# A change to a kernel

A Trainium2 kernel in raw Bass. Each change is traced through the code before it is run; then its result is given, and at the end why.

## The inputs

From the reference program:

~~~python
kernel_name = 'mk_xattn_ffn_d1_seqx_r4_10a197'
~~~

The reference program's inputs, by name, type and shape:

~~~text
x: float32 [16, 112, 256]
ctx_1024: float32 [16, 375, 256]
L0_xattn_w_sim: float32 [768]
L0_xattn_b_sim: float32 [1]
L0_xattn_W_qv: float32 [1024, 256]
L0_xattn_b_qv: float32 [256]
L0_ffn_ln1_w: float32 [4, 256]
L0_ffn_ln2_w: float32 [4, 256]
L0_ffn_wq: float32 [4, 256, 1024]
L0_ffn_wk: float32 [4, 256, 256]
L0_ffn_wv: float32 [4, 256, 256]
L0_ffn_wo: float32 [4, 1024, 256]
L0_ffn_wr: float32 [4, 256, 8]
L0_ffn_wg: float32 [4, 8, 256, 512]
L0_ffn_wu: float32 [4, 8, 256, 512]
L0_ffn_wd: float32 [4, 8, 512, 256]
~~~

## The kernel

This version passes the check below. Parts that the changes do not touch are left out, as marked.

~~~python
from contextlib import ExitStack
import concourse.bass as bass
from concourse import mybir
ALU = mybir.AluOpType
ACT = mybir.ActivationFunctionType
AX_X = mybir.AxisListType.X
F32 = mybir.dt.float32
BF16 = mybir.dt.bfloat16
U32 = mybir.dt.uint32
I32 = mybir.dt.int32
B, S, D = 16, 112, 256
CTX = 375
# ... lines 13 to 16 left out
KD = D // 128
# ... lines 18 to 24 left out
SLOT = 128
DECS = 5
PARTS = ((0, 9), (9, 13), (13, 16))
NPART = len(PARTS)
PN = max(z - a for a, z in PARTS)
WHOLE = -(-(PARTS[0][1] * S * TOPK - E * (SLOT - 1)) // SLOT)
NT = B * S * TOPK // SLOT + E - 1
TILES = ((NT + 1) // 2, NT // 2)
FIRST = PARTS[0][1] * S * TOPK // SLOT + E
NK = NT - E
MA = PARTS[0][1] * S // SLOT
MORE = [-(-(z - PARTS[0][1]) * S // SLOT) for a, z in PARTS]
HROWS = NT * SLOT
# ... lines 38 to 60 left out
def constants():
# ... lines 62 to 75 left out
    c[:, C_M:C_M + MA] = SLOT * (1 + np.arange(MA))
    c[:, C_T:C_T + NK] = np.arange(NK)
    c[:, C_G:C_G + E] = SLOT * (WHOLE + np.arange(E))
# ... lines 79 to 88 left out
        self.engine, self.sem, self.base, self.n = engine, sem, base, 0
# ... lines 90 to 93 left out
def xattn_ffn(nc, x, ctx_1024, w_sim, b_sim, W_qv, b_qv, ln1_w, ln2_w, wq, wk, wv, wo, wr, wg, wu, wd, const, out):
    with ExitStack() as stack:
# ... lines 96 to 107 left out
        at = [0]
        def part(width, p=128):
            at[0] += width
            assert at[0] <= 24576
            return arena[0:p, at[0] - width:at[0]]
# ... lines 113 to 153 left out
        y_late = [arena[0:S, i * TOPK * D:(i + 1) * TOPK * D].rearrange("p (k d) -> p k d", k=TOPK) for i in range(B - PARTS[0][1])]
        xeT = [sb(f"xeT{u}", [128, KD, SLOT]) for u in range(2)]
# ... lines 156 to 179 left out
        at[0] = 0
        route = sb("route", [S, (4 * PN * TOPK + 1) * E + PN * TOPK])
        def route_part(width):
            at[0] += width
            return route[:, at[0] - width:at[0]]
# ... lines 185 to 187 left out
        oh_b = [sb(f"oh_b{h}", [S, (z - a) * TOPK + 2, E], BF16) for h, (a, z) in enumerate(PARTS)]
# ... lines 189 to 212 left out
        ps = stack.enter_context(nc.psum_tensor("ps", [128, 8, 512], F32))
# ... lines 214 to 225 left out
        late = [sem(f"late{b}") for b in range(PARTS[0][1], B)]
# ... lines 227 to 240 left out
        m_tx, m_g, m_u, m_th, m_dn, moe_done = (sem(n) for n in ("m_tx", "m_g", "m_u", "m_th", "m_dn", "moe_done"))
        m_xT, m_tanh, m_hT = (sem(n) for n in ("m_xT", "m_tanh", "m_hT"))
# ... lines 243 to 262 left out
        def _(sp):
# ... lines 264 to 325 left out
            def layer_io(l, last):
# ... lines 327 to 332 left out
                def load_tile(T, u, peeled=False):
# ... lines 334 to 336 left out
                    sp.dma_start(xe[u], sorted_x[bass.ds((NT - 1) * SLOT - T * SLOT, SLOT), :]).then_inc(ld_xe[u], 16)
                def store_tile(T, u):
                    sp.wait_ge(m_y, l * NT + T + 1)
                    sp.dma_start(sorted_y[bass.ds(T * SLOT, SLOT), :], ye[u]).then_inc(st_ye[u], 16)
# ... lines 341 to 371 left out
                sp.wait_ge(scattered[0], (l + 1) * 16 * PARTS[0][1] * TOPK)
# ... lines 373 to 412 left out
        def _(pool):
# ... lines 414 to 421 left out
            def norm_factors(out, var, at=0):
                width = var.shape[-1]
                alone(pool)
                eps(pool.tensor_scalar(g_tmp[:, at:at + width], var, EPS, None, ALU.add))
                return pool.tensor_tensor(out, g_tmp[:, at:at + width], cst[0:S, C_H:C_H + width], ALU.pow)
# ... lines 427 to 434 left out
                    pool.wait_ge(p_done, b - 3)
                pool.tensor_tensor(ehT[:, b % 4, :, :], encT[:, b % 8, :, :], hqT[:, b % 4, :, :], ALU.mult).then_inc(eh_ready, 1)
            def add_bias(b):
                if b == 0:
                    pool.wait_ge(ld_wq, 32)
                pool.tensor_tensor(res[:, b, :], x_sb[:, b, 0:D], bqv, ALU.add).then_inc(xb_ready, 1)
            def arrange_weights(n):
                pool.wait_ge(ld_raw, n * 16 * 2)
                alone(pool)
                for k in range(KD):
                    for h in range(2):
                        for a in range(2):
                            for p in range(2):
                                src = raw[:, k, 0:NH * HD].rearrange("x (p j i h a d) -> x p h a i j d", p=2, j=2, i=4, h=2, a=2)[:, p, h, a]
                                dst = wqk_s[:, k, 2 + 4 * p:6 + 4 * p, :].rearrange("x i (j a h d) -> x h a i j d", j=2, a=2, h=2)[:, h, a]
                                pool.tensor_copy(dst, src)
                            src = raw[:, k, NH * HD:(NH + NKV) * HD].rearrange("x (p j h a d) -> x h a p j d", p=2, j=2, h=2, a=2)[:, h, a]
                            dst = wqk_s[:, k, 0:2, :].rearrange("x p (j a h d) -> x h a p j d", j=2, a=2, h=2)[:, h, a]
                            last = pool.tensor_copy(dst, src)
                last.then_inc(aw_ready, 1)
            def gather(l, b):
                if b >= 2:
                    pool.wait_ge(d_yr, l * B + b - 1)
                alone(pool)
                for k in range(TOPK):
                    pool.indirect_dma_start(
                        out=y_in[:, b % 2, k, :], out_offset=None,
                        in_=sorted_y[0:FIRST * SLOT, :] if b < PARTS[0][1] else sorted_y,
                        in_offset=bass.IndirectOffsetOnAxis(ap=pos[:, b, k:k + 1], axis=0)).then_inc(gathered[b % 2], 16)
            def in_factors(l, g):
                pool.wait_ge(a_sq1, l * B + 2 * g + 2)
                c = g % 2 * 2
                norm_factors(r1[:, c:c + 2], ms1[:, c:c + 2], c).then_inc(g_r1, 1)
            def out_factors(l, h):
                a, z = PARTS[h]
                pool.wait_ge(a_sq2, l * B + z)
                norm_factors(r2[:, 0:z - a], ms2[:, a:z], GB).then_inc(g_r2, 1)
            def add_rotated(l, g, m):
                pool.wait_ge(d_rope, l * 40 + g * LOADS + m + 1)
                q = q_flat[g % 2][:, (m - 1) * GN:m * GN]
                pool.tensor_tensor(q, q, rope[m % 2][:, :], ALU.add).then_inc(g_rope, 1)
            def stored(l, tiles):
                for u in range(2):
                    pool.wait_ge(st_ye[u], (l - 1) * 16 * TILES[u] + (tiles + 1 - u) // 2 * 16 + 16)
            SOONER = (3, 7)
            def attention(l):
                for b in range(B):
                    g, odd = b // 2, b % 2
                    if odd and g + 2 < NP:
                        in_factors(l, g + 2)
                    if l and b + LEAD + 1 < B:
                        if b + LEAD + 1 == PARTS[0][1]:
                            stored(l, NT)
                        gather(l, b + LEAD + 1)
                    if g + 1 < NP:
                        for m in (2, 3, 4) if odd else (1,):
                            if b == RANK_STEP + 2:
# ... lines 492 to 499 stand in the diff
            def scatter_row(h, b, k):
                pool.indirect_dma_start(
                    out=sorted_x if h == 0 else sorted_x[0:HROWS - WHOLE * SLOT, :],
                    out_offset=bass.IndirectOffsetOnAxis(ap=pos_x[:, b, k:k + 1], axis=0),
                    in_=x_sb[:, b, :], in_offset=None).then_inc(scattered[min(h, 1)], 16)
            def scatter(h, b):
                for k in range(TOPK):
                    scatter_row(h, b, k)
            def scatter_first(l, a, z):
                if a == 0:
                    pool.wait_ge(d_pos, l * NPART + 1)
                    alone(pool)
# ... lines 512 to 518 stand in the diff
                    alone(pool)
                    for b in range(*PARTS[h]):
                        scatter(h, b)
                pool.wait_ge(scattered[1], (l + 1) * 16 * (B - PARTS[0][1]) * TOPK)
                for u in range(2):
                    pool.wait_ge(m_r, l * NT + WHOLE + u - 1)
                    row = (NT - 1 - WHOLE - u) * SLOT
                    pool.dma_start(xe[u], sorted_x[row:row + SLOT, :]).then_inc(ld_late[u], 16)
            def ahead(l):
                stored(l, FIRST)
                for b in range(4):
                    gather(l, b)
                in_factors(l, 0)
                gather(l, 4)
                gather(l, 5)
                in_factors(l, 1)
                for m in range(1, LOADS):
                    add_rotated(l, 0, m)
            pool.wait_ge(ld_const, 16)
            for i in range(-4, B + 4):
                if 0 <= i + 3 < B:
                    row_factors(i + 3, 0)
                if 0 <= i - 4 < B:
                    row_factors(i - 4, 1)
                if 0 <= i - 1 < B:
                    product(i - 1)
                    add_bias(i - 1)
                if 0 < i - HEAD_STEP < LOADS:
                    if i - HEAD_STEP > 1:
                        add_rotated(0, 0, i - HEAD_STEP - 1)
                if i == HEAD_STEP - 2:
                    in_factors(0, 0)
                if i == HEAD_STEP + 2:
                    in_factors(0, 1)
                if i == HEAD_STEP + LOADS:
                    add_rotated(0, 0, LOADS - 1)
                if ZERO_FROM <= i < B:
                    n = i - ZERO_FROM
                    pool.dma_start(sorted_x[rows * n:rows * n + rows, :].rearrange("(r p) d -> p r d", p=ZP), zero).then_inc(st_zero, 16)
                if i == HEAD_STEP - 4:
                    arrange_weights(1)
            for l in range(L - 1):
                attention(l)
                move_rows(l)
                arrange_weights(l + 2)
                ahead(l + 1)
            attention(L - 1)
            move_rows(L - 1)
            stored(L, FIRST)
            for b in range(PARTS[0][1]):
                gather(L, b)
            stored(L, NT)
            for b in range(PARTS[0][1], B):
                i = b - PARTS[0][1]
                for k in range(TOPK):
                    pool.indirect_dma_start(
                        out=y_late[i][:, k, :], out_offset=None, in_=sorted_y,
                        in_offset=bass.IndirectOffsetOnAxis(ap=pos[:, b, k:k + 1], axis=0)).then_inc(late[i], 16)
        @block.tensor
        def _(pe):
# ... lines 579 to 646 left out
            def norm_turn(l, g, k, bank, at):
                if k == 0:
                    pe.wait_ge(a_xn1, l * B + 2 * g + 2)
                for u in range(2):
                    last = pe.transpose(ps[:, bank, at + u * S:at + u * S + S],
                                        xn1[:, u, :].rearrange("p (m k) -> p k m", k=KD)[:, k], ident[0:S, 0:S])
                last.then_inc(p_t1, 1)
            def heads_of(l, g, m, bank):
                for x in range(2):
                    n = 2 * m + x
                    for k in range(KD):
                        last = pe.matmul(ps[:, bank, x * TN:x * TN + TN], wqk_s[:, k, n, :], xnT[:, g % 2, k, :],
                                         start=(k == 0), stop=(k == KD - 1))
                last.then_inc(p_qk, 1)
            def values(l, g, bank):
                for u in range(2):
                    for k in range(KD):
                        last = pe.matmul(ps[0:S, bank, u * D:u * D + NKV * HD], xnT[:, g % 2, k, u * S:u * S + S],
# ... lines 665 to 675 left out
                        js = slice(64 * j, 64 * j + 64)
                        pe.matmul(out(j)[:, :, k0:k1], causal_b[js, part, :], bc(rows_b[js, part, k0:k1], 1, [64, 4, k1 - k0]),
                                  start=(part == 0), stop=False)
                for i in range(4):
                    for j in range(2):
                        js = slice(64 * j, 64 * j + 64)
                        last = pe.matmul(out(j)[:, i, :], qT[g % 2][js, 4 * p + i, u * S:u * S + S],
                                         keys[g % 2][js, p, u * S:u * S + S], start=False, stop=(i == 3))
                last.then_inc(p_sc, 1)
            def layer(l, last_layer):
                def turn_probs(b, unit):
                    p, j = unit // 2, unit % 2
                    if j == 0:
                        pe.wait_ge(d_norm, l * 32 + 2 * b + p + 1)
                    if unit >= 2:
                        pe.wait_ge(a_pt, l * 64 + b * 4 + unit - 1)
                    for i in range(4):
                        last = pe.transpose(ps[0:S, 4 + j, i * S:i * S + S], prob[:, p * 8 + j * 4 + i, :], ident[0:S, 0:S])
                    last.then_inc(p_pt, 1)
                def weigh(b):
                    if b:
                        pe.wait_ge(d_wo, l * B + b)
                        pe.wait_ge(d_lg, l * B + b)
                    for unit in range(4):
                        p, j = unit // 2, unit % 2
                        pe.wait_ge(a_pt, l * 64 + b * 4 + 2 * p + 2)
                        last = pe.matmul(ps[64 * j:64 * j + 64, 6 + p, 0:GN], v_s[:, b % 4, unit * HD:unit * HD + HD],
                                         probT[:, unit, :], start=True, stop=True)
                        if j == 1:
                            last.then_inc(p_ot, 1)
                def turn_x(b):
                    pe.wait_ge(d_wo, l * B + b + 1)
                    for k in range(KD):
                        last = pe.transpose(ps[:, 7, k * S:k * S + S],
                                            x_sb[:, b, 0:D].rearrange("p (m k) -> p k m", k=KD)[:, k], ident[0:S, 0:S])
                    last.then_inc(p_t2, 1)
                def route_logits(b):
                    pe.wait_ge(a_t2, l * B + b + 1)
                    for k in range(KD):
                        last = pe.matmul(ps[0:S, 7, TN:TN + E], x2T[:, k, :], wr_l[:, k, :],
                                         start=(k == 0), stop=(k == KD - 1))
                    last.then_inc(p_lg, 1)
                def out_project(b, p):
                    pe.wait_ge(a_ot, l * 32 + 2 * b + p + 1)
                    for i in range(4):
                        last = pe.matmul(ps[0:S, 6, 0:D], oT[:, p, i * S:i * S + S], wo_s[:, 4 * p + i, :],
                                         start=(p == 0 and i == 0), stop=(p == 1 and i == 3))
                    if p:
                        last.then_inc(p_wo, 1)
                def count_rows(h, bank):
                    pe.wait_ge(d_oh, l * NPART + h + 1)
                    N = (PARTS[h][1] - PARTS[h][0]) * TOPK
                    out_w = (N + 1) * E
                    hot = oh_b[h][:, :, :].rearrange("p a e -> p (a e)")
                    pe.matmul(ps[0:S, bank, RANKS:RANKS + out_w], ones_b[:, :], hot[:, 0:out_w], start=True, stop=False)
                    for n in range(2, N + 1):
                        pe.matmul(ps[0:S, bank, RANKS + n * E:RANKS + out_w], ones_b[:, :], hot[:, E:E + out_w - n * E],
                                  start=False, stop=False)
                    pe.matmul(ps[0:S, bank, RANKS:RANKS + out_w], low_b[:, :], hot[:, E:E + out_w], start=False, stop=True).then_inc(p_rt, 1)
                wr_l = wr_s[:, bass.ds(l, 1), :, :].rearrange("p a k e -> p (a k) e")
                def turn_tile(T, u, n, bank=5, at=0):
                    if isinstance(T, int) and WHOLE <= T < WHOLE + 2:
                        pe.wait_ge(ld_late[u], (l + 1) * 16)
                    else:
                        late_one = 0 if isinstance(T, int) and T < WHOLE else 1
                        pe.wait_ge(ld_xe[u], (l * (TILES[u] - 1) - late_one) * 16 + n * 16)
                    if not (isinstance(T, int) and T < 2):
                        pe.wait_ge(m_xT, l * NT + T)
                    for k in range(KD):
                        last = pe.transpose(ps[:, bank, at + k * SLOT:at + k * SLOT + SLOT],
                                            xe[u][:, 0:D].rearrange("p (m k) -> p k m", k=KD)[:, k], ident)
                    last.then_inc(m_tx, 1)
                def up(T, u, e, w, bank, done):
                    for k in range(KD):
                        last = pe.matmul(ps[:, bank, :], xeT[u][:, k, :], w[:, bass.ds(e * 1024 + k * 512, 512)],
                                         start=(k == 0), stop=(k == KD - 1))
                    last.then_inc(done, 1)
                def turn_hidden(T):
                    n = l * (EARLY + 1) + min(T, EARLY)
                    pe.wait_ge(m_h, l * NT + T + 1)
                    if T:
                        pe.wait_ge(m_hT, n)
                    for c in range(4):
                        last = pe.transpose(ps[:, 4, c * SLOT:c * SLOT + SLOT],
                                            hid.rearrange("p (h m w) -> p h w m", h=2, w=2)[:, c // 2, c % 2], ident)
                    last.then_inc(m_th, 1)
                def down(T, u, n, e):
                    if n is None:
                        pe.wait_ge(m_hT, l * (EARLY + 1) + min(T, EARLY) + 1)
                        rows = hidT
                    else:
                        pe.wait_ge(ld_hid[u], l * HID * 16 + n * 16)
                        rows = hidG[u].rearrange("p (h t w) -> p h w t", h=2, w=2)
                    if not (isinstance(T, int) and T == 0):
                        pe.wait_ge(m_y, l * NT + T)
                    for c in range(4):
                        chunk = rows[:, c, :] if n is None else rows[:, c // 2, c % 2, :]
                        last = pe.matmul(ps[:, 6, u * D:u * D + D], chunk, wd_s[:, bass.ds(e * 1024 + c * D, D)],
                                         start=(c == 0), stop=(c == 3))
                    last.then_inc(m_dn, 1)
                def expert_of(T):
                    return pe.value_load(tile_e[0:1, bass.ds(T, 1)], min_val=0, max_val=E - 1)
                def early_turns(T):
                    n = l + 1
                    if T == AHEAD + 3:
                        pe.wait_ge(d_rt, l * NPART + NPART)
                        for k in range(KD):
                            norm_turn(n, 0, k, 7, k * TN)
                    if T == AHEAD + 7:
                        norm_turn(n, 1, 0, 5, 256)
                    if T == AHEAD + 8:
                        pe.wait_ge(a_t1, n * B + 3)
                        norm_turn(n, 1, 1, 5, 256)
                def early_heads(T):
                    n, m = l + 1, T - AHEAD - 3
                    if m == 0:
                        pe.wait_ge(aw_ready, n + 1)
                        pe.wait_ge(a_t1, n * B + 2)
                    if 0 < m < LOADS:
                        pe.wait_ge(d_rope, n * 40 + m)
                    if 0 <= m < LOADS:
                        heads_of(n, 0, m, 7)
                def iteration(b):
                    g, odd = b // 2, b % 2
                    more = g + 1 < NP
                    if b:
                        if odd and more and b > 1:
                            pe.wait_ge(d_rope, l * 40 + (g + 1) * LOADS + 1)
                        if not odd:
                            pe.wait_ge(d_rope, l * 40 + g * LOADS + LOADS - 1)
                        if b == B - 1:
                            pe.wait_ge(m_xT, l * NT + 2)
                        scores(l, b, 0)
                        if b == B - 2:
                            out_project(b - 1, 0)
                        if odd and more:
                            pe.wait_ge(d_rope, l * 40 + (g + 1) * LOADS + 2)
                        if b == RANK_STEP + 1:
                            pe.wait_ge(d_rt, l * NPART + 1)
                        if b == MID_STEP + 1:
                            pe.wait_ge(d_rt, l * NPART + 2)
                        scores(l, b, 1)
                        if b == 1:
                            pe.wait_ge(ld_wo, (l + 1) * 16 * 4)
                        if b == B - 1:
                            pe.wait_ge(ld_mw, (l + 1) * 16 * 3 * E)
                            pe.wait_ge(d_te, l * 2 + 1)
                            e0, e1 = expert_of(0), expert_of(1)
                        if b != B - 2:
                            out_project(b - 1, 0)
                        out_project(b - 1, 1)
                    if b == 0:
                        pe.wait_ge(ld_wv, (l + 1) * 16)
                        values(l, 0, 7)
                        pe.wait_ge(a_exp, l * 32 + 1)
                        pe.wait_ge(a_t1, l * B + 4)
                        heads_of(l, 1, 0, 2)
                    else:
                        pe.wait_ge(a_exp, l * 32 + 2 * b + 1)
                        if not odd:
                            if more:
                                values(l, g, 0)
                        elif more:
                            heads_of(l, g + 1, 2, 0)
                        else:
                            up(0, 0, e0, wg_s, 0, m_g)
                    turn_probs(b, 0)
                    turn_probs(b, 1)
                    if b:
                        turn_x(b - 1)
                    if more:
                        if not odd:
                            pe.wait_ge(a_exp, l * 32 + 2 * b + 1)
                            pe.wait_ge(a_t1, l * B + 2 * (g + 1) + 2)
                        heads_of(l, g + 1, 3 if odd else 0 if b else 1, 1 if b else 3)
                    elif odd:
# ... lines 852 to 861 stand in the diff
                        pe.wait_ge(a_exp, l * 32 + 2 * b + 2)
                        if b:
                            heads_of(l, g + 1, 4 if odd else 1, 2)
                    else:
                        pe.wait_ge(a_exp, l * 32 + 2 * b + 2)
                        if odd:
                            up(1, 1, e1, wg_s, 2, m_g)
                    if b == RANK_STEP:
                        count_rows(0, 3)
                    if b == MID_STEP:
                        count_rows(1, 3)
                    if b == 0:
                        pe.wait_ge(moe_done, l + 1)
                    if not odd:
                        pe.wait_ge(a_v, l * NP + g + 1)
                    if odd and g + 2 < NP:
                        pe.wait_ge(a_pt, l * 64 + b * 4 + 3)
                        for k in range(KD):
                            norm_turn(l, g + 2, k, 4, k * TN)
                    weigh(b)
                def tile(T, u, n, first=False, early=False, end=False, count=False):
                    e = expert_of(T)
                    if not first:
                        pe.wait_ge(m_xT, l * NT + T + 1)
                        pe.wait_ge(m_h, l * NT + T - 1)
                        up(T, u, e, wg_s, 2 * u, m_g)
                        if isinstance(T, int) and T <= EARLY:
                            turn_hidden(T - 1)
                        if isinstance(T, int) and T == EARLY + 1:
                            turn_tile(T + 1, 1 - u, n)
                    if count:
                        pe.wait_ge(d_lg, (l + 1) * B)
                        count_rows(2, 7)
                    if early:
                        early_turns(T)
                    up(T, u, e, wu_s, 2 * u + 1, m_u)
                    if first:
                        turn_x(B - 1)
                    if not end and not (isinstance(T, int) and T == EARLY + 1):
                        turn_tile(T + 1, 1 - u, n)
                    if early:
                        early_heads(T)
                    if early and end:
                        pe.wait_ge(m_h, l * NT + NT - 1)
                        scores(l + 1, 0, 0)
                    if isinstance(T, int) and T <= EARLY:
                        down(T - 1, 1 - u, None, expert_of(T - 1))
                    elif not (isinstance(T, int) and T == EARLY + 1):
                        down(T - 2, u, n - 1 - u - EARLY // 2, expert_of(T - 2))
                    if first:
                        route_logits(B - 1)
                def pair(i):
                    tile(i * 2, 0, i + 1)
                    tile(i * 2 + 1, 1, i + 2)
                for b in range(B):
                    iteration(b)
                turn_hidden(0)
# ... lines 919 to 984 left out
        def _(act):
            def make_bf16():
                act.wait_ge(ld_const2, 16)
                act.activation(rows_b[:, :, :], cst[:, C_ROWS:C_CAUSAL].rearrange("p (a k) -> p a k", a=2), ACT.Copy).then_inc(c_bf, 1)
                act.activation(causal_b[:, :, :], cst[:, C_CAUSAL:C_G].rearrange("p (a k) -> p a k", a=2), ACT.Copy).then_inc(c_bf, 1)
                act.activation(low_b[:, :], cst[0:S, C_LOW:C_LOW + S], ACT.Copy).then_inc(c_bf, 1)
                act.activation(ones_b[:, :], cst[0:S, C_ONE:C_ONE + S], ACT.Copy).then_inc(c_bf, 1)
            def copy_hq(b):
                act.wait_ge(hq_done, b + 1)
                act.activation(hqT[:, b % 4, :, :], ps[:, 5, 0:KD * S].rearrange("p (k i) -> p k i", k=KD),
                               ACT.Copy).then_inc(hq_ready, 1)
# ... lines 996 to 1007 left out
            def copy_turned(b):
                for k in range(KD):
                    act.wait_ge(xT_done, 3 * b + k + 1)
                    act.activation(decT[:, k, :], ps[:, k, 0:CTX], ACT.Copy).then_inc(decT_ready, 1)
                act.wait_ge(xT_done, 3 * b + 3)
                act.activation(encT[:, b % 8, :, :], ps[:, 2, 0:KD * S].rearrange("p (k i) -> p k i", k=KD),
                               ACT.Copy).then_inc(encT_ready, 1)
            def scale_attn(b):
                act.wait_ge(rec_ready, b + 1)
                act.activation(attn[b % 2][:, 0:CTX], attn[b % 2][:, 0:CTX], ACT.Copy, scale=row_rec[:, b:b + 1]).then_inc(attn_ready, 1)
            def copy_attn(b):
                act.wait_ge(aT_done, b + 1)
                act.activation(attnT, ps[0:CR, 4, 0:CB * S].rearrange("p (c i) -> p c i", c=CB), ACT.Copy).then_inc(aT_ready, 1)
            def copy_batt(m):
                act.activation(batt_col, ps[0:S, 4, BT_COL:BT_COL + 2], ACT.Copy).then_inc(bt_col, 1)
            def copy_contexts(m):
                act.activation(hcT[:, 2 * m:2 * m + 2, :], ps[:, 4, BT_HC:BT_HC + 2 * KD].rearrange("p (j k) -> p j k", j=2),
                               ACT.Copy).then_inc(hc_ready, 1)
            def square_in(l, b, first=False):
                if first:
                    act.wait_ge(x_ready, b + 1)
                else:
                    act.wait_ge(d_x, l * B + b + 1)
                if b:
                    act.wait_ge(a_sq1, l * B + b)
                act.activation(xsq[:, 0, :], x_sb[:, b, 0:D], ACT.Square, scale=1.0 / 16,
                               accum_out=ms1[:, b % 4:b % 4 + 1]).then_inc(a_sq1, 1)
            def norm_in(l, g):
                act.wait_ge(g_r1, l * NP + g + 1)
                for u in range(2):
                    b = 2 * g + u
                    act.activation(xn1[:, u, :], x_sb[:, b, 0:D], ACT.Copy, scale=r1[:, b % 4:b % 4 + 1]).then_inc(a_xn1, 1)
            def copy_in(l, g, k, bank, at, turned=2):
                act.wait_ge(p_t1, l * B + 2 * g + turned)
                if not isinstance(l, int):
                    alone(act)
                scale = ln1T[:, l, k:k + 1] if isinstance(l, int) else ln1T[:, bass.ds(l, 1), k]
                act.activation(xnT[:, g % 2, k, :], ps[:, bank, at:at + TN], ACT.Copy, scale=scale).then_inc(a_t1, 1)
            def copy_values(l, g, bank):
                act.wait_ge(p_v, l * NP + g + 1)
                c = g % 2 * 2
                act.activation(v_s[:, c:c + 2, :], ps[0:S, bank, :].rearrange("p (u n) -> p u n", u=2), ACT.Copy).then_inc(a_v, 1)
            def exponents(l, b, p, n0=0, n1=8):
                act.wait_ge(d_max, l * 32 + 2 * b + p + 1)
                for n in range(8 * p + n0, 8 * p + n1):
                    bank, h = n // 4 + score_bank(b, p) - 2 * p, n % 4
                    last = act.activation(prob[:, n, :], ps[0:S, bank, h * S:h * S + S], ACT.Exp,
                                          bias=nmax[:, b % 2, n:n + 1], scale=SCALE, accum_out=rsum[:, b % 2, n:n + 1])
                if n1 == 8:
                    last.then_inc(a_exp, 1)
            def layer(l, last_layer):
                def copy_probs(b, unit):
                    act.wait_ge(p_pt, l * 64 + b * 4 + unit + 1)
                    act.activation(probT[:, unit, :], ps[0:S, 4 + unit % 2, 0:GN], ACT.Copy).then_inc(a_pt, 1)
                def copy_outputs(b, p):
                    act.wait_ge(p_ot, l * 32 + 2 * b + p + 1)
                    act.activation(oT[:, p, :], ps[:, 6 + p, 0:GN], ACT.Copy).then_inc(a_ot, 1)
                def square_out(b):
                    act.wait_ge(d_wo, l * B + b + 1)
                    if b:
                        act.wait_ge(a_sq2, l * B + b)
                    act.activation(xsq[:, 1, :], x_sb[:, b, 0:D], ACT.Square, scale=1.0 / 16,
                                   accum_out=ms2[:, b:b + 1]).then_inc(a_sq2, 1)
                def copy_out(b):
                    act.wait_ge(p_t2, l * B + b + 1)
                    alone(act)
                    for k in range(KD):
                        last = act.activation(x2T[:, k, :], ps[:, 7, k * S:k * S + S], ACT.Copy,
                                              scale=ln2T[:, bass.ds(l, 1), k])
                    last.then_inc(a_t2, 1)
                def gate_exponents(h):
                    act.wait_ge(d_gate, l * NPART + h + 1)
                    n = PARTS[h][1] - PARTS[h][0]
                    act.activation(gate[:, 1, 0:n], gate[:, 0, 0:n], ACT.Exp).then_inc(a_rt, 1)
                def copy_tile(T, u, bank=5, at=0):
                    act.wait_ge(m_tx, l * NT + T + 1)
                    alone(act)
                    for k in range(KD):
                        last = act.activation(xeT[u][:, k, :], ps[:, bank, at + k * SLOT:at + k * SLOT + SLOT], ACT.Copy,
                                              scale=ln2T[:, bass.ds(l, 1), k])
                    last.then_inc(m_xT, 1)
                def tanh(T, u):
                    act.wait_ge(m_g, l * NT + T + 1)
                    act.wait_ge(m_r, l * NT + T + 1)
                    if not (isinstance(T, int) and T == 0):
                        act.wait_ge(m_h, l * NT + T)
                    act.activation(th, ps[:, 2 * u, :], ACT.Tanh, scale=er[:, u, 0:1]).then_inc(m_tanh, 1)
                def copy_hidden(T):
                    act.wait_ge(m_th, l * (EARLY + 1) + min(T, EARLY) + 1)
                    if T:
                        act.wait_ge(m_dn, l * NT + (T if T < EARLY else T - 1))
                    act.activation(hidT, ps[:, 4, :].rearrange("p (c t) -> p c t", c=4), ACT.Copy).then_inc(m_hT, 1)
                def iteration(b):
                    g, odd = b // 2, b % 2
                    if b:
                        copy_outputs(b - 1, 0)
                        copy_outputs(b - 1, 1)
                    if not odd and 0 < g < NP - 1:
                        for k in range(KD):
                            copy_in(l, g + 1, k, 4, k * TN)
                    if b + LEAD - 1 < B:
                        square_in(l, b + LEAD - 1)
                    if b:
                        exponents(l, b, 0)
                        exponents(l, b, 1)
                    else:
                        for u in range(2):
                            act.wait_ge(st_ye[u], l * 16 * TILES[u] + 16)
                    if not odd and b != B - 2:
                        copy_values(l, g, 0 if b else 7)
                    copy_probs(b, 0)
                    copy_probs(b, 1)
                    if b:
                        copy_out(b - 1)
                    if b == B - 2:
                        copy_values(l, g, 0)
                    if odd and g + 2 < NP:
                        norm_in(l, g + 2)
                    copy_probs(b, 2)
                    copy_probs(b, 3)
                    if b == B - 2:
                        copy_tile(0, 0, 1)
                        copy_tile(1, 1, 1, KD * SLOT)
                    if b == B - 1:
                        tanh(0, 0)
                    if b:
                        square_out(b - 1)
                    if b == RANK_STEP + 1:
                        gate_exponents(0)
                    if b == MID_STEP + 1:
                        gate_exponents(1)
                def early(T, place):
                    n, at = l + 1, T - AHEAD
                    if place == 0:
                        if at == 2:
                            square_in(n, 1)
                        if at == 3:
                            for k in range(KD):
                                copy_in(n, 0, k, 7, k * TN)
                    else:
                        if at == 1:
                            square_in(n, 0)
                        if at == 2:
                            norm_in(n, 0)
                        if at == 3:
                            square_in(n, 2)
                        if at == 4:
                            square_in(n, 3)
                        if at == 5:
                            norm_in(n, 1)
                        if at == 7:
                            copy_in(n, 1, 0, 5, 256, 1)
                        if at == 8:
                            copy_in(n, 1, 1, 5, 256)
                def tile(T, u, first=False, ahead=False, end=False):
                    tanh(T, u)
                    if first:
                        copy_out(B - 1)
                        square_out(B - 1)
                    elif isinstance(T, int) and T <= EARLY:
                        copy_hidden(T - 1)
                    if ahead:
                        early(T, 0)
                    if not end:
                        copy_tile(T + 1, 1 - u)
                    if ahead:
                        early(T, 1)
                for b in range(B):
                    iteration(b)
                copy_outputs(B - 1, 0)
                copy_outputs(B - 1, 1)
                copy_hidden(0)
                tile(1, 1, first=True)
                tile(2, 0)
                tile(3, 1)
                gate_exponents(2)
                for T in range(4, EARLY + 2):
                    tile(T, T % 2)
                with act.Fori(EARLY // 2 + 1, AHEAD // 2) as i:
                    tile(i * 2, 0)
                    tile(i * 2 + 1, 1)
                for T in range(AHEAD, NT):
                    tile(T, T % 2, ahead=not last_layer, end=(T == NT - 1))
# ... lines 1191 to 1251 left out
        def _(dve):
# ... lines 1253 to 1313 left out
            def combine(step, l, b):
                rows = [y_in[:, b % 2, k, :] for k in range(TOPK)]
                if l == L and b >= PARTS[0][1]:
                    dve.wait_ge(late[b - PARTS[0][1]], 16 * TOPK)
                    rows = [y_late[b - PARTS[0][1]][:, k, :] for k in range(TOPK)]
# ... lines 1319 to 1328 left out
            def rotate(step, l, g, m, bank, between=None):
# ... lines 1330 to 1340 left out
                dve.stream_shuffle(rope[m % 2][:, :], ps[:, bank, 0:GN], [(i + 16) % 32 for i in range(32)]).then_inc(step.sem, 1)
                step.n += 1
                dve.tensor_tensor(tokens(out_c), tokens(ps[:, bank, 0:GN]), bc(cst[:, C_COS:C_COS + S], 1, [128, GB, S]), ALU.mult)
# ... lines 1344 to 1361 left out
            def layer(l, last_layer):
# ... lines 1363 to 1382 left out
                def choose(h):
                    b0, b1 = PARTS[h]
# ... lines 1385 to 1391 left out
                def factors(h):
                    b0, b1 = PARTS[h]
# ... lines 1394 to 1406 left out
                def copy_ranks(h, bank):
                    N = (PARTS[h][1] - PARTS[h][0]) * TOPK
                    dve.wait_ge(p_rt, l * NPART + h + 1)
                    step(dve.tensor_copy(rank_all[:, 0:(N + 1) * E], ps[0:S, bank, RANKS:RANKS + (N + 1) * E]))
                    dve.sem_inc(d_rt, 1)
                def tiles_of_first():
                    N = PARTS[0][1] * TOPK
# ... lines 1414 to 1416 left out
                def starts_of_first():
                    N = PARTS[0][1] * TOPK
# ... lines 1419 to 1425 left out
                    step(dve.tensor_scalar(whole[:, :], whole[:, :], float(SLOT), None, ALU.mult))
                    step(dve.tensor_tensor(over[:, :], total, whole[:, :], ALU.subtract))
                    step(dve.scalar_tensor_tensor(out=first[:, :], in0=ends[:, 0, :], scalar=float(SLOT), in1=whole[:, :],
# ... lines 1429 to 1431 left out
                def place_first(part):
                    N = PARTS[0][1] * TOPK
# ... lines 1434 to 1443 left out
                    step(dve.tensor_scalar(far, rank, float(WHOLE * SLOT), float(E * SLOT), ALU.is_ge, ALU.mult))
                    step(dve.tensor_tensor(far, far, spread(jump[:, :], N), ALU.subtract))
                    step(dve.tensor_tensor(far, far, mask, ALU.mult))
                def tiles_of_middle():
                    N = (PARTS[1][1] - PARTS[1][0]) * TOPK
# ... lines 1449 to 1457 left out
                    step(dve.scalar_tensor_tensor(out=far_mid[:, :], in0=far_mid[:, :], scalar=float(SLOT), in1=cst[0:S, C_G:C_G + E],
                                                  op0=ALU.mult, op1=ALU.subtract))
                    step(dve.tensor_scalar(far_mid[:, :], far_mid[:, :], float((E - 1) * SLOT), None, ALU.add))
                def place_middle():
                    N = (PARTS[1][1] - PARTS[1][0]) * TOPK
# ... lines 1463 to 1465 left out
                    step(dve.tensor_scalar(far, rank, float(SLOT), None, ALU.is_ge))
# ... lines 1467 to 1470 left out
                def open_tiles():
                    step(dve.tensor_scalar(limit[:, :], extra[:, :], float(SLOT), float(SLOT), ALU.mult, ALU.add))
# ... lines 1473 to 1475 left out
                def tiles_of_last():
                    N = (PARTS[2][1] - PARTS[2][0]) * TOPK
# ... lines 1478 to 1487 left out
                    step(dve.scalar_tensor_tensor(out=jump[:, :], in0=jump[:, :], scalar=float(SLOT), in1=base[:, :],
                                                  op0=ALU.mult, op1=ALU.subtract))
                    step(dve.scalar_tensor_tensor(out=jump[:, :], in0=jump[:, :], scalar=float(E * SLOT), in1=limit[:, :],
                                                  op0=ALU.add, op1=ALU.subtract))
                def place_last():
                    N = (PARTS[2][1] - PARTS[2][0]) * TOPK
# ... lines 1494 to 1510 left out
                def places(h, rank):
                    b0, b1 = PARTS[h]
# ... lines 1513 to 1518 left out
                    step(dve.tensor_scalar(posn[:, 0:N], y, SLOT - 1, None, ALU.bitwise_and))
                    step(dve.tensor_scalar(posn[:, 0:N], posn[:, 0:N], 2.0, float((NT - 1) * SLOT), ALU.mult, ALU.add))
                    dve.tensor_tensor(x, posn[:, 0:N], y, ALU.subtract).then_inc(d_pos, 1)
                def gates(h):
                    b0, b1 = PARTS[h]
# ... lines 1524 to 1528 left out
                for b in range(B):
# ... lines 1530 to 1538 left out
                    if b == RANK_STEP:
                        choose(0)
                    if b == RANK_STEP + 1:
                        starts_of_first()
                    if b == RANK_STEP + 2:
# ... lines 1544 to 1552 left out
                    if b == RANK_STEP + 1:
# ... lines 1554 to 1577 left out
                    if b == RANK_STEP:
                        copy_ranks(0, 3)
                        tiles_of_first()
                    if b == RANK_STEP + 1:
# ... lines 1582 to 1610 left out
                def early(T):
                    n, at = l + 1, T - AHEAD
                    if 3 <= at < 3 + LOADS:
                        rotate(step, n, 0, at - 3, 7)
                    if at < LEAD:
                        rows_in(step, n, at)
# ... lines 1617 to 1730 left out
RANK_STEP = PARTS[0][1] + 1
MID_STEP = PARTS[1][1] + 1
AHEAD = NT - 9
# ... lines 1734 to 1756 left out
~~~

## The check

Each version is built for the chip and then run in the instruction-level simulator with its race detector on. The run must end, and the outputs must be finite and agree with the reference within bounds. A version can fail by a data race, a semaphore race, a deadlock, NaN or inf, wrong values, a read of memory that it has not written, or a refusal by the build. The simulator fills memory that was never written with NaN and refuses most reads of bytes that still belong to an earlier tile.

## Change 1, to the kernel above

~~~diff
--- before.py
+++ after.py
@@ -492,8 +492,6 @@
                                 scatter_first(l, 0, SOONER[0])
                             if b == RANK_STEP + 3 and m == 2:
                                 scatter_first(l, *SOONER)
-                            if b == RANK_STEP + 3 and m > 2:
-                                scatter_row(0, SOONER[1], m - 3)
                             add_rotated(l, g + 1, m)
                     if b == PARTS[0][1]:
                         out_factors(l, 0)
@@ -512,7 +510,7 @@
                 for b in range(a, z):
                     scatter(0, b)
             def move_rows(l):
-                scatter_first(l, SOONER[1] + 1, PARTS[0][1])
+                scatter_first(l, SOONER[1], PARTS[0][1])
                 for h in range(1, NPART):
                     out_factors(l, h)
                     pool.wait_ge(d_pos, l * NPART + h + 1)
@@ -852,10 +850,11 @@
                         up(0, 0, e0, wu_s, 1, m_u)
                     else:
                         values(l, g, 0)
+                    turn_probs(b, 2)
+                    turn_probs(b, 3)
+                    if b == B - 2:
                         for T in range(2):
                             turn_tile(T, T, 1, 1, T * KD * SLOT)
-                    turn_probs(b, 2)
-                    turn_probs(b, 3)
                     if b:
                         route_logits(b - 1)
                     if more:
~~~

### Trace

1. The hunks in order.
 - Attention loop: `scatter_row(0, SOONER[1], m - 3)` at `b == RANK_STEP + 3`, m > 2, goes. It touches `sorted_x`, `pos_x`, `scattered[0]`.
 - `move_rows`: the range starts at `SOONER[1]` instead of `SOONER[1] + 1`; same buffers.
 - Tensor queue, `iteration`, no-more even branch: the two `turn_tile` calls (PSUM bank 1, offsets 0 and `KD * SLOT` = 256, `xe[0]`, `xe[1]`, `m_tx`) move behind `turn_probs(b, 2)` and `turn_probs(b, 3)` (banks 4 and 5, `p_pt`), guarded by `b == B - 2`.

2. Are all rows still scattered once? RANK_STEP = 9 + 1 = 10, so the removed site is b = 13: odd, g = 6, m in (2, 3, 4), so m - 3 was 0 and 1. That was row 7, both k. Afterwards rows 0..2, then 3..6, then 7..8 from `move_rows` are issued. Nine rows times TOPK remains the total that SP awaits in `sp.wait_ge(scattered[0], (l + 1) * 16 * PARTS[0][1] * TOPK)`. The count closes.

3. Does row 7 lose its wait for positions? `pool.wait_ge(d_pos, l * NPART + 1)` with `alone(pool)` sits in the a == 0 call, earlier on the same Pool program. The later call stays behind that wait, and `pos_x` of part 0 is written before that increment. It closes.

4. Could the later scatter deadlock against the Tensor queue? At b = 14 `turn_tile(0, 0, 1, ...)` waits for `ld_xe[0]`, which needs the SP load after all of `scattered[0]`. Row 8 was already issued from `move_rows`, so that load already depended on Pool finishing `attention`. Pool's printed attention loop has no wait at b = 14 and 15, so it needs nothing there from the moved transposes. No cycle appears.

5. Which iteration runs the moved lines? NP covers B/2 = 8 groups, so g + 1 < NP fails for b = 14 and 15. The old else branch was b = 14; the new guard is b = 14. Same trips, offsets 0 and 256, each 256 fp32 wide: together they fill one 512-column bank.

6. Is bank 1 free when the transposes start? Before them stands `pe.wait_ge(a_exp, l * 32 + 2 * b + 1)`, so the first half's exponents are done. `values(l, g, 0)` uses bank 0. At b = 15, `pe.wait_ge(m_xT, l * NT + 2)` precedes `scores(l, b, 0)`, so both copies finish before any reuse. These edges hold.

7. Do `turn_probs(14, 2)` and `(14, 3)` have their inputs earlier? They wait on `d_norm` at 2b + 2 and on `a_pt` at b * 4 + unit - 1, that is, one and two of the four copies. ScalarE supplies these from `copy_probs(b, 0)` and `(b, 1)`, with no need of a tile. No hang.

8. Now ScalarE at b = 14: `copy_probs(b, 0)`, `(b, 1)`, `copy_out(13)`, `copy_values`, `copy_probs(b, 2)`, `copy_probs(b, 3)`, then `copy_tile(0, 0, 1)` and `copy_tile(1, 1, 1, KD * SLOT)`. What kept `copy_tile(0)` off bank 1 while `turn_tile(1)` writes it? Its own wait is `act.wait_ge(m_tx, l * NT + T + 1)`, for l = 0 the value 1, met by tile 0's transposes alone.

9. Before the change, `copy_probs(14, 2)` waited `p_pt` >= 14 * 4 + 3 = 59, an increment issued behind both turn_tiles. The Trainium skill's TensorE page says matmuls complete in program order, so reaching 59 meant tile 1's transposes had landed. That was the ordering edge.

10. After the change, 59 and 60 are reached ahead of the tiles. ScalarE passes both probability copies, then waits for m_tx = 1. TensorE raises it at tile 0's last transpose and goes to `turn_tile(1)`: `ld_xe[1]` is its only wait, because `T < 2` skips `m_xT`. Nothing makes it wait for `copy_tile(0)`, and nothing makes `copy_tile(0)` wait for it.

11. Are disjoint columns enough? ScalarE reads columns 0..255 of bank 1 on 128 partitions, TensorE writes 256..511 of that bank on the same partitions. The Trainium skill's PSUM page says two engines on one bank and quadrant collide even at disjoint columns, and that the hardware does not arbitrate. `alone(act)` concerns ScalarE's own queue by its argument; its body is left out.

12. Comparable places keep this edge: `early_turns` puts `pe.wait_ge(a_t1, n * B + 3)` between two transposes sharing bank 5.

13. Forecast: the scatter move is sound. The reordering leaves `copy_tile(0)`'s read of bank 1 unordered with `turn_tile(1)`'s write, in every layer, so a PSUM bank conflict is the first fault expected.

Verdict before the run: it fails with a data race (chance of passing: 6 in 100).

### Result

The version failed with a data race.

~~~text
PsumBankConflict: PSUM bank conflict (core 0): Activation READ(ps) and the earlier PE WRITE(ps) both use PSUM bank 1, partitions 0-31, and nothing orders them: the earlier instruction is PE instruction #1517 and engine Activation is only synchronized with PE instructions through #1515.
Prior Instruction I-5072 :  PE Matmult out=[dt.float32@ps_set+896:[[4096, 128], [1, 128]]] in=[dt.float32@cst_set:[[1163, 128], [1, 128]], dt.float32@xe1_set+1:[[260, 128], [2, 128]]] start_tensor_calc=True stop_tensor_calc=True is_transpose=True tile_size=(128, 128) tile_position=(0, 0)  update:S[m_tx]++1
Current Instruction I-18218 : ACT Activation out=[dt.float32@xeT0_set:[[256, 128], [1, 128]]] in=[dt.float32@ps_set+512:[[4096, 128], [1, 128]], 0, dt.float32@ln2T_set:[[8, 128], [2, 1]], 0] func=ActivationFunctionType.Copy 
~~~

## Trying a fix

Steps 9 to 11 found it: PE #1517 is tile 1's second transpose (`ps+896`), Activation is synchronized through #1515, and `copy_tile(0, 0, 1)` reads `ps+512`. A repair needs tile 1's `m_tx` count before that read. Waiting on ScalarE keeps both moves; printed comparable places already wait.

~~~diff
--- before.py
+++ after.py
@@ -1126,4 +1126,5 @@
                     copy_probs(b, 3)
                     if b == B - 2:
+                        act.wait_ge(m_tx, l * NT + 2)
                         copy_tile(0, 0, 1)
                         copy_tile(1, 1, 1, KD * SLOT)
~~~

At `m_tx` = l * NT + 2 both tiles' transposes have landed, so neither copy reads bank 1 beside a TensorE write. `turn_tile(1)` needs only `ld_xe[1]`, never a copy of tile 0, so the wait adds no cycle. The next increment, from tile 2, follows both copies through `m_xT`. A second fault hidden in left-out SP or DVE lines is the remaining, small risk. Chance of passing: 92 in 100.

The patched version passed the check.

The run confirms that the added wait for tile 1's `m_tx` removes the conflict and that the check finds no second fault; the patched version was not run on a chip. The patch cures the fault and keeps both moves. It gives up the overlap of `copy_tile(0, 0, 1)` with tile 1's transposes, which in one shared bank was the fault itself. The sentence "A repair needs tile 1's `m_tx` count before that read" is too strict: a wait on TensorE for `m_xT` at l * NT + 1 before tile 1's transposes would order the same pair the other way round, as the wait in `early_turns` does for bank 5; no run tried it.

## Why change 1 failed

A ScalarE read and a TensorE write of one PSUM bank and quadrant need an order, which `copy_probs(b, 2)` gave before the change through a `p_pt` count raised behind both tiles. On a chip overlapping accesses would go wrong: the Trainium skill's PSUM page measures `PSUM_COLLISION` and wrong reads for this pair, disjoint columns included.

The trace in hindsight. The forecast was right. Steps 8 to 10 decided it. Step 7 is false in part: "They wait on `d_norm` at 2b + 2"; only unit 2 does, because unit 3 has j = 1 and the wait sits under `if j == 0`. The conclusion there is untouched. The result agrees with step 11 on disjoint columns and on `alone(act)`: neither prevented the report. Steps 3 and 4 rest partly on left-out lines (the alias `x` in `places`, the SP loads), and step 6 on the left-out `score_bank`. The patched version keeps the scatter move and passed, which bears out that the move is sound, though no run tested that hunk alone.

To carry over. When PSUM-writing instructions are moved past others on TensorE, check which later semaphore had been telling the reading engine that they were finished; a reader waiting only for the first of two tiles in one bank and quadrant is unordered with the second, even at other columns, unless another wait orders them, such as one that holds the second tile until the read is done.
